# A change to a kernel

A Trainium2 kernel in raw Bass for eight cores. Each change is traced through the code before it is run; then its result is given, and at the end why.

## The inputs

From the reference program:

~~~python
kernel_name = 'mk_recurrent_d1_jaxref_2048_06e6ce'
~~~

The reference program's inputs, by name, type and shape, before any split over the cores:

~~~text
L0_attn_x: float32 [4, 4096, 2048]
L0_attn_Wq: float32 [2048, 2048]
L0_attn_Wk: float32 [2048, 2048]
L0_attn_Wv: float32 [2048, 2048]
L0_attn_Wo: float32 [2048, 2048]
L0_ffn_shared_w1: float32 [2, 2048, 1408]
L0_ffn_shared_b1: float32 [2, 1408]
L0_ffn_shared_w2: float32 [2, 1408, 2048]
L0_ffn_shared_b2: float32 [2, 2048]
L0_ffn_routed_w1: float32 [16, 2048, 1408]
L0_ffn_routed_b1: float32 [16, 1408]
L0_ffn_routed_w2: float32 [16, 1408, 2048]
L0_ffn_routed_b2: float32 [16, 2048]
L0_ffn_centroids: float32 [16, 2048]
L0_ffn_bias: float32 [16]
~~~

## The kernel

This version passes the check below. Parts that the changes do not touch are left out, as marked.

~~~python
import numpy as np
import ml_dtypes
from contextlib import ExitStack
import concourse.bass as bass
import concourse.mybir as mybir
from concourse.bass_utils import run_bass_kernel_spmd
F32 = mybir.dt.float32
BF16 = mybir.dt.bfloat16
I32 = mybir.dt.int32
AF = mybir.ActivationFunctionType
ALU = mybir.AluOpType
AX = mybir.AxisListType
D = 2048
DC = 16
T = 2048
HALO = 512
TK = 2560
NT = 16
NTA = 20
H = 16
DH = 128
FF = 1408
FCN = 11
NE = 18
NR = 16
KR = 4
SCALE = float(128 ** -0.5)
EPS = 1e-5
BT = 128
NBK = (T * KR + NR * (BT - 1)) // BT
# ... lines 31 to 36 stand in the diff
    def __init__(self, nc, ctx):
        self.nc, self.ctx = nc, ctx
        self.h = {}
        self.c = {}
    def sem(self, name):
        if name not in self.h:
            self.h[name] = self.ctx.enter_context(self.nc.semaphore(name))
            self.c[name] = 0
        return self.h[name]
    def inc(self, name, instr, k):
        instr.then_inc(self.sem(name), k)
        self.c[name] += k
    def n(self, name):
        return self.c.get(name, 0)
def bc(ap, dims):
    return bass.AP(ap.tensor, ap.offset, [list(ap.ap[0])] + [list(d) for d in dims])
def build_program():
    nc = bass.Bass("TRN2", target_bir_lowering=False)
    x_own = nc.dram_tensor("x_own", [T, D], F32, kind="ExternalInput").ap()
    x_halo = nc.dram_tensor("x_halo", [HALO, D], F32, kind="ExternalInput").ap()
# ... lines 57 to 65 stand in the diff
    b2h = nc.dram_tensor("b2h", [NE, D], F32, kind="ExternalInput").ap()
    cenh = nc.dram_tensor("cenT", [128, DC * 16], F32, kind="ExternalInput").ap()
    gbh = nc.dram_tensor("gbias", [1, 16], F32, kind="ExternalInput").ap()
    cosh = nc.dram_tensor("cosf", [128, TK], F32, kind="ExternalInput").ap()
    sinh = nc.dram_tensor("sinf", [128, TK], F32, kind="ExternalInput").ap()
    p128h = nc.dram_tensor("p128", [128, 128], F32, kind="ExternalInput").ap()
    idh = nc.dram_tensor("iden", [128, 128], F32, kind="ExternalInput").ap()
    maskh = nc.dram_tensor("masksb", [128, 25 * 128], F32, kind="ExternalInput").ap()
    uph = nc.dram_tensor("upper", [128, 128], F32, kind="ExternalInput").ap()
    rch = nc.dram_tensor("rconst", [128, 16 + NK + NBK + 1], F32, kind="ExternalInput").ap()
    tokh = nc.dram_tensor("tokid", [128, NT], I32, kind="ExternalInput").ap()
    outh = nc.dram_tensor("out", [T, D], F32, kind="ExternalOutput").ap()
    qt_d = nc.dram_tensor("qt_d", [NT * 128, H * 128], BF16, kind="Internal").ap()
    kt_d = nc.dram_tensor("kt_d", [NTA * 128, H * 128], BF16, kind="Internal").ap()
    v_d = nc.dram_tensor("v_d", [TK, D], BF16, kind="Internal").ap()
    s_d = nc.dram_tensor("s_d", [T, D], BF16, kind="Internal").ap()
    xnr_d = nc.dram_tensor("xnr_d", [T, D], BF16, kind="Internal").ap()
# ... lines 83 to 91 stand in the diff
    L = Ledger(nc, gctx)
    PH = L.sem("ph")
    pno = [0]
    idenb = gctx.enter_context(nc.sbuf_tensor("idenb", [128, 128], BF16))
    p128b = gctx.enter_context(nc.sbuf_tensor("p128b", [128, 128], BF16))
    stats = gctx.enter_context(nc.sbuf_tensor("stats", [128, NTA, 2], F32))
    ones2 = gctx.enter_context(nc.sbuf_tensor("ones2", [128, 128], BF16))
    gate = gctx.enter_context(nc.sbuf_tensor("gate", [128, KR, NT], F32))
    slot_i = gctx.enter_context(nc.sbuf_tensor("slot_i", [128, KR, NT], I32))
    epsb = gctx.enter_context(nc.sbuf_tensor("epsb", [128, 1], F32))
    sF = ExitStack()
# ... lines 103 to 108 stand in the diff
    sA = ExitStack()
    xnT = sA.enter_context(nc.sbuf_tensor("xnT", [128, DC, T], BF16))
    sB = ExitStack()
    xnTh = sB.enter_context(nc.sbuf_tensor("xnTh", [128, DC, HALO], BF16))
    cosf = sB.enter_context(nc.sbuf_tensor("cosf_s", [128, TK], F32))
    sinf = sB.enter_context(nc.sbuf_tensor("sinf_s", [128, TK], F32))
    sC = ExitStack()
    iden32 = sC.enter_context(nc.sbuf_tensor("iden32", [128, 128], F32))
    cenT = sC.enter_context(nc.sbuf_tensor("cenT_s", [128, DC, 16], F32))
    ones1 = sC.enter_context(nc.sbuf_tensor("ones1", [1, 128], F32))
    gbias = sC.enter_context(nc.sbuf_tensor("gbias_s", [1, 16], F32))
    bplane = sC.enter_context(nc.sbuf_tensor("bplane", [128, 16], F32))
    upb = sC.enter_context(nc.sbuf_tensor("upb", [128, 128], BF16))
    rcon = sC.enter_context(nc.sbuf_tensor("rcon", [128, 16 + NK + NBK + 1], F32))
    tokid = sC.enter_context(nc.sbuf_tensor("tokid_s", [128, NT], I32))
    sgr = sC.enter_context(nc.sbuf_tensor("sgr", [128, NT, 16], F32))
    block = gctx.enter_context(nc.Block())
    def barrier(names):
        pno[0] += 1
        @block.sync
        def _(sy):
            for s in names:
                sy.wait_ge(L.sem(s), L.n(s))
            sy.sem_inc(PH, 1)
# ... lines 133 to 148 stand in the diff
        p128s = p0.enter_context(nc.sbuf_tensor("p128s", [128, 128], F32))
        ups = p0.enter_context(nc.sbuf_tensor("ups", [128, 128], F32))
        psbp = p0.enter_context(nc.psum_tensor("psbp", [128, 16], F32))
        @block.sync
        def _(sy):
            for dst, src in [(iden32, idh), (gbias, gbh), (b232, b2h), (p128s, p128h),
                             (ups, uph), (rcon, rch), (tokid, tokh)]:
                i = sy.dma_start(out=dst[:], in_=src)
                L.inc("c_dma", i, 16)
            i = sy.dma_start(out=cenT[:], in_=cenh.rearrange("p (dc j) -> p dc j", dc=DC))
            L.inc("c_dma", i, 16)
            for j in range(2):
                i = sy.dma_start(out=b1s[:, j, :], in_=b1t[j * 128:(j + 1) * 128, :])
                L.inc("c_dma", i, 16)
        @block.gpsimd
        def _(g):
            g.wait_ge(L.sem("c_dma"), L.n("c_dma"))
            g.memset(ones1[:], 1.0)
            g.memset(ones2[:], 1.0)
            g.memset(GTb[:], 1.0)
            g.memset(epsb[:], EPS)
            g.tensor_copy(out=idenb[:], in_=iden32[:])
# ... lines 171 to 185 left out
    def xnT_sl(tt, dc, lo=0, hi=128):
        if tt < 4:
            return xnTh[:, dc, tt * 128 + lo:tt * 128 + hi]
        return xnT[:, dc, (tt - 4) * 128 + lo:(tt - 4) * 128 + hi]
    def xnT_grp(dc, g):
        if g == 0:
            return xnTh[:, dc, :]
        return xnT[:, dc, (g - 1) * 512:g * 512]
    with ExitStack() as p1:
        xb = [p1.enter_context(nc.sbuf_tensor(f"xb{i}", [128, D], F32)) for i in range(3)]
        xn32 = [p1.enter_context(nc.sbuf_tensor(f"xn32_{i}", [128, D], F32)) for i in range(3)]
        xnT32 = [p1.enter_context(nc.sbuf_tensor(f"xnT32_{i}", [128, DC, 128], F32))
# ... lines 198 to 204 left out
        def _(sy):
            prol(sy)
            for tt in range(NTA):
                if tt >= 3:
                    sy.wait_ge(L.sem("p1_xn"), tt - 2)
                src = x_halo[tt * 128:(tt + 1) * 128, :] if tt < 4 else \
                    x_own[(tt - 4) * 128:(tt - 3) * 128, :]
                i = sy.dma_start(out=xb[tt % 3][:], in_=src)
                L.inc(f"p1_xd{tt % 3}", i, 16)
        @block.gpsimd
        def _(g):
            prol(g)
            for ot in range(NT):
# ... lines 218 to 224 left out
                precast(g, min(ot, PC_LN), min(ot + 1, PC_LN))
        @block.scalar
        def _(s):
            prol(s)
            def evacuate(tt):
# ... lines 230 to 233 left out
                for b in range(4):
                    s.wait_ge(L.sem("p1_tr"), 4 * tt + b + 1)
                    dst = xnT32[ot % 2][:, 4 * b:4 * b + 4, :] if ot >= 0 else \
                        xnTh[:, 4 * b:4 * b + 4, tt * 128:(tt + 1) * 128]
                    i = s.copy(out=dst, in_=pst[b][:])
# ... lines 239 to 253 left out
        def _(v):
            prol(v)
            def normalise(tt):
# ... lines 257 to 259 left out
                v.drain()
# ... lines 261 to 265 left out
                i = v.tensor_scalar(out=xn32[tt % 3][:], in0=xb[tt % 3][:],
                                    scalar1=stats[:, tt, 0:1], scalar2=stats[:, tt, 1:2],
                                    op0=ALU.subtract, op1=ALU.mult)
                L.inc("p1_xn", i, 1)
            for tt in range(NTA):
# ... lines 271 to 273 left out
                v.drain()
# ... lines 275 to 280 left out
            v.drain()
            normalise(NTA - 1)
        @block.tensor
        def _(t):
            prol(t)
            def emit_scores(ot):
                t.wait_ge(L.sem("p1_ev"), 4 * (ot + 5))
                for dc in range(DC):
                    i = t.matmul(pssc[:, ot, 0:16], xnT32[ot % 2][:, dc, :], cenT[:, dc, :],
                                 start=(dc == 0), stop=(dc == DC - 1))
                L.inc("p1_scm", i, 1)
            for tt in range(NTA):
                t.wait_ge(L.sem("p1_xn"), tt + 1)
                for b in range(4):
                    if tt >= 1:
                        t.wait_ge(L.sem("p1_ev"), 4 * (tt - 1) + b + 1)
                    for q in range(4):
                        dc = 4 * b + q
                        i = t.transpose(out=pst[b][:, q, :],
                                        in_=xn32[tt % 3][:, dc * 128:(dc + 1) * 128],
# ... lines 301 to 308 left out
    wvb = [pv.enter_context(nc.sbuf_tensor(f"wvb{i}", [128, DC, 512], BF16)) for i in range(2)]
    def load_wv(g_, do):
        for q in range(2):
            i = g_.dma_start(out=wvb[do % 2][:, q * 8:(q + 1) * 8, :],
                             in_=bass.AP(wvT.tensor, q * 8 * 128 * D + do * 512,
                                         [[D, 128], [128 * D, 8], [1, 512]]))
            L.inc(f"v_wd{do % 2}", i, 16)
    with ExitStack() as p2:
        wbf = [p2.enter_context(nc.sbuf_tensor(f"wbf{i}", [128, DC, 128], BF16)) for i in range(4)]
# ... lines 318 to 337 left out
        for gi, (ck, g, part) in enumerate(groups):
            lastg[ck] = gi
            firstg.setdefault(ck, gi)
        def grp_meta(gi):
            ck, g, part = groups[gi]
            h = ck if part == 0 else ck - 16
            if part == 0:
                off = HALO + g * 512
                dst = qt_d
                scale = SCALE
                rhs_g = g + 1
            else:
                off = g * 512
                dst = kt_d
                scale = 1.0
                rhs_g = g
            return ck, h, g, off, dst, scale, rhs_g
        def emit_qw(g_, gi):
            ck, h, g, off, dst, scale, rhs_g = grp_meta(gi)
            g_.wait_ge(L.sem("p2_rt"), gi + 1)
            t0 = off if dst is kt_d else g * 512
            dsta = bass.AP(dst.tensor, (t0 // 128) * 128 * (H * 128) + h * 128,
                           [[H * 128, 128], [128 * H * 128, 4], [1, 128]])
            i = g_.dma_start(out=dsta,
# ... lines 362 to 373 left out
        def _(g_):
            prol(g_)
            for ck in range(NCK):
                if ck >= 4:
                    g_.wait_ge(L.sem("p2_mm"), lastg[ck - 4] + 1)
                i = g_.dma_start(out=wbf[ck % 4][:].rearrange("p dc f -> p (dc f)"),
                                 in_=wqk[chunks[ck] * 128:(chunks[ck] + 1) * 128, :])
                L.inc(f"p2_wd{ck % 4}", i, 16)
                n0, n1 = (ck * (PC_QK - PC_LN) // NCK, (ck + 1) * (PC_QK - PC_LN) // NCK)
                precast(g_, PC_LN + n0, PC_LN + n1)
                if ck >= NCK - 2:
                    load_wv(g_, ck - NCK + 2)
        @block.tensor
        def _(t):
            prol(t)
            for gi in range(len(groups)):
                ck, h, g, off, dst, scale, rhs_g = grp_meta(gi)
# ... lines 391 to 395 left out
                for dc in range(DC):
                    i = t.matmul(psq[gi % 2][:], wbf[ck % 4][:, dc, :],
                                 xnT_grp(dc, rhs_g), start=(dc == 0), stop=(dc == 15))
# ... lines 399 to 413 left out
        def _(s):
            prol(s)
            for gi in range(len(groups)):
                ck, h, g, off, dst, scale, rhs_g = grp_meta(gi)
# ... lines 418 to 428 left out
        def rope_finish(v, j):
            _, _, _, off, _, _, _ = grp_meta(j)
            v.wait_ge(L.sem("p2_sh"), j + 1)
            i = v.tensor_tensor(out=t2b[:], in0=pshf[j % 2][:],
                                in1=sinf[:, off:off + 512], op=ALU.mult)
            L.inc("p2_t2", i, 1)
            v.wait_ge(L.sem("p2_ea"), j + 1)
            v.tensor_tensor(out=t1b[0][:], in0=qa32[j % 2][:],
                            in1=cosf[:, off:off + 512], op=ALU.mult)
            v.drain()
            if j >= 2:
                v.wait_ge(L.sem(f"p2_qw{j % 2}"), 16 * ((j - 2) // 2 + 1))
            i = v.tensor_tensor(out=qstg[j % 2][:], in0=t1b[0][:],
                                in1=t2b[:], op=ALU.add)
            L.inc("p2_rt", i, 1)
            v.drain()
# ... lines 445 to 454 left out
    with pv as pr:
        def r3(name, dt=F32):
            return pr.enter_context(nc.sbuf_tensor(name, [128, NT, 16], dt))
# ... lines 458 to 482 left out
        eb = pr.enter_context(nc.sbuf_tensor("eb", [128, NBK], F32))
        chg = pr.enter_context(nc.sbuf_tensor("chg", [128, NBK], F32))
        bidf = pr.enter_context(nc.sbuf_tensor("bidf", [128, NBK], F32))
        widf = pr.enter_context(nc.sbuf_tensor("widf", [128, NBK], F32))
        bidx = pr.enter_context(nc.sbuf_tensor("bidx", [128, NBK], I32))
        zer = pr.enter_context(nc.sbuf_tensor("zer", [128, NSLOT // 128], I32))
# ... lines 489 to 496 left out
        pcol = rcon[:, 16 + NK + NBK:17 + NK + NBK]
        @block.vector
        def _(v):
            prol(v)
            v.tensor_tensor(out=sc[:], in0=sgr[:], in1=bc(bplane[:], [[0, NT], [1, 16]]),
                            op=ALU.add)
            v.drain()
            for r in range(KR):
                src = sc if r == 0 else cur[(r - 1) % 2]
                v.reduce_max(out=mr[:, r, :], in_=src[:], axis=AX.X)
                v.drain()
                v.tensor_tensor(out=eq[:], in0=src[:], in1=bc(mr[:, r, :], [[1, NT], [0, 16]]),
                                op=ALU.is_equal)
                v.drain()
                v.tensor_tensor(out=cand[:], in0=eq[:], in1=rev_b, op=ALU.mult)
                v.drain()
                v.reduce_max(out=mi[:], in_=cand[:], axis=AX.X)
                v.drain()
                v.tensor_tensor(out=oh[r][:], in0=cand[:], in1=bc(mi[:], [[1, NT], [0, 16]]),
                                op=ALU.is_equal)
                v.drain()
                if r < KR - 1:
                    v.scalar_tensor_tensor(out=cur[r % 2][:], in0=oh[r][:], scalar=-3e38,
                                           in1=src[:], op0=ALU.mult, op1=ALU.add)
                    v.drain()
            v.tensor_tensor(out=mk0[:], in0=oh[0][:], in1=oh[1][:], op=ALU.add)
            v.tensor_tensor(out=mk1[:], in0=oh[2][:], in1=oh[3][:], op=ALU.add)
            v.drain()
            i = v.tensor_tensor(out=mkb[:], in0=mk0[:], in1=mk1[:], op=ALU.add)
            L.inc("r_mk", i, 1)
            v.tensor_tensor(out=mkf[:], in0=mk0[:], in1=mk1[:], op=ALU.add)
            v.tensor_tensor(out=ms[0][:], in0=mr[:, 0, :], in1=mr[:, 1, :], op=ALU.add)
            v.drain()
            v.tensor_tensor(out=ms[1][:], in0=ms[0][:], in1=mr[:, 2, :], op=ALU.add)
            v.drain()
            v.tensor_tensor(out=ms[0][:], in0=ms[1][:], in1=mr[:, 3, :], op=ALU.add)
            v.drain()
            v.tensor_single_scalar(out=ms[1][:], in_=ms[0][:], scalar=1e-8, op=ALU.max)
            v.drain()
            v.reciprocal(out=rec[:], in_=ms[1][:])
            v.drain()
            v.tensor_tensor(out=gate[:], in0=mr[:], in1=bc(rec[:], [[0, KR], [1, NT]]),
                            op=ALU.mult)
            v.tensor_tensor(out=tmp3[:], in0=sc[:], in1=mkf[:], op=ALU.mult)
            v.drain()
            i = v.tensor_tensor(out=gm[:], in0=tmp3[:], in1=bc(rec[:], [[1, NT], [0, 16]]),
                                op=ALU.mult)
# ... lines 544 to 547 left out
            v.drain()
            for t_ in range(1, NT):
                v.tensor_tensor(out=off[:, t_, :], in0=off[:, t_ - 1, :],
                                in1=tot_s[:, t_ - 1, :], op=ALU.add)
                v.drain()
            v.tensor_tensor(out=nex[:], in0=off[:, NT - 1, :], in1=tot_s[:, NT - 1, :],
                            op=ALU.add)
            v.drain()
            v.tensor_tensor(out=bcmp[:], in0=bc(nex[:], [[1, 16], [0, NK]]), in1=kio_b,
                            op=ALU.is_gt)
            v.drain()
            v.reduce_sum(out=blk[:], in_=bcmp[:], axis=AX.X)
            v.drain()
            v.tensor_copy(out=cum[0][:], in_=blk[:])
            v.drain()
            for k in range(4):
                st = 1 << k
                a, b = cum[k % 2], cum[(k + 1) % 2]
                v.tensor_tensor(out=b[:, st:], in0=a[:, st:], in1=a[:, :16 - st], op=ALU.add)
                v.tensor_copy(out=b[:, :st], in_=a[:, :st])
                v.drain()
            v.tensor_tensor(out=base[:], in0=cum[0][:], in1=blk[:], op=ALU.subtract)
            v.tensor_tensor(out=slot[:], in0=pspre[:], in1=off[:], op=ALU.add)
            v.tensor_tensor(out=ecmp[:], in0=bc(cum[0][:], [[0, NBK], [1, 16]]), in1=bio_b,
                            op=ALU.is_le)
            v.drain()
            v.scalar_tensor_tensor(out=tmp3[:], in0=bc(base[:], [[0, NT], [1, 16]]),
                                   scalar=float(BT), in1=slot[:], op0=ALU.mult, op1=ALU.add)
            v.reduce_sum(out=eb[:], in_=ecmp[:], axis=AX.X)
            v.drain()
            for r in range(KR):
                v.tensor_tensor(out=oh[r][:], in0=oh[r][:], in1=tmp3[:], op=ALU.mult)
            v.drain()
            for r in range(KR):
                v.reduce_sum(out=slf[:, r, :], in_=oh[r][:], axis=AX.X)
            v.drain()
            i = v.tensor_copy(out=slot_i[:], in_=slf[:])
            L.inc("r_sl", i, 1)
            v.tensor_single_scalar(out=widf[:], in_=eb[:], scalar=float(NR - 1), op=ALU.min)
            v.drain()
            v.memset(chg[:, 0:1], 1.0)
            v.tensor_tensor(out=chg[:, 1:], in0=widf[:, 1:], in1=widf[:, :NBK - 1],
                            op=ALU.not_equal)
            v.tensor_scalar(out=bidf[:], in0=widf[:], scalar1=128.0, scalar2=pcol,
                            op0=ALU.mult, op1=ALU.add)
# ... lines 593 to 598 stand in the diff
            v.tensor_single_scalar(out=widf[:], in_=eb[:], scalar=SKIP, op=ALU.add)
            v.drain()
            i = v.tensor_copy(out=widx[:], in_=widf[:])
            L.inc("r_wi", i, 1)
        def prefix_counts(t):
            t.wait_ge(L.sem("r_mk"), 1)
            i = t.matmul(pspre[:].rearrange("p t e -> p (t e)"), upb[:],
                         mkb[:].rearrange("p t e -> p (t e)"), start=True, stop=True)
            L.inc("r_pre", i, 1)
            i = t.matmul(pstot[:].rearrange("p t e -> p (t e)"), ones2[:],
                         mkb[:].rearrange("p t e -> p (t e)"), start=True, stop=True)
            L.inc("r_pre", i, 1)
        def gates_T(t, q4):
            if q4 == 0:
                t.wait_ge(L.sem("r_gm"), 1)
            for k in range(4):
                i = t.transpose(out=psgt[:, k * 128:(k + 1) * 128],
                                in_=gm[:, q4 * 4 + k, :], identity=iden32[:])
            L.inc("r_gt", i, 1)
        @block.tensor
        def _(t):
            prol(t)
            for gv in range(4 * NTA):
                do, tt = divmod(gv, NTA)
                if tt == 0:
                    t.wait_ge(L.sem(f"v_wd{do % 2}"), 32 * (do // 2 + 1))
# ... lines 625 to 632 left out
                for dc in range(DC):
                    i = t.matmul(psv[gv % 3][:], xnT_sl(tt, dc), wvb[do % 2][:, dc, :],
                                 start=(dc == 0), stop=(dc == DC - 1))
# ... lines 636 to 651 left out
        def _(g):
# ... lines 653 to 660 left out
            for r in range(KR):
                for t_ in range(NT):
                    i = g.indirect_dma_start(
                        out=inv_d,
                        out_offset=bass.IndirectOffsetOnAxis(ap=slot_i[:, r, t_:t_ + 1], axis=0),
                        in_=tokid[:, t_:t_ + 1], in_offset=None)
# ... lines 667 to 669 left out
            precast(g, PC_QK, PC_V)
# ... lines 671 to 673 left out
            for k in range(NBK):
                i = g.indirect_dma_start(
                    out=b1r[:, k, :], out_offset=None, in_=b1rt,
                    in_offset=bass.IndirectOffsetOnAxis(ap=bidx[:, k:k + 1], axis=0))
                L.inc("r_b1", i, 16)
        @block.sync
        def _(sy):
            prol(sy)
            for j in range(NT // 2):
                i = sy.dma_start(
                    out=xnT_d[j * 128:(j + 1) * 128, :].rearrange("p (dc t) -> p dc t", dc=DC),
                    in_=xnT[:, :, j * 256:(j + 1) * 256])
                L.inc("v_xt", i, 16)
            for gv in range(4 * NTA):
                do, tt = divmod(gv, NTA)
                sy.wait_ge(L.sem("v_ev"), gv + 1)
                i = sy.dma_start(out=v_d[tt * 128:(tt + 1) * 128, do * 512:(do + 1) * 512],
# ... lines 691 to 703 left out
    wb1 = [sW.enter_context(nc.sbuf_tensor(f"wb1_{g}", [128, DC, 128 * (hi - lo)], BF16))
           for g, (lo, hi) in enumerate(W1G)]
    with ExitStack() as p4:
# ... lines 707 to 728 left out
        def _(sy):
# ... lines 730 to 742 left out
            def store(e):
                qt, do = divmod(e, 4)
                sy.wait_ge(L.sem("a_sev"), e + 1)
                i = sy.dma_start(out=s_d[qt * 128:(qt + 1) * 128, do * 512:(do + 1) * 512],
                                 in_=sst[e % 3][:])
                L.inc(f"a_st{e % 3}", i, 16)
            load_q(0)
            for kt in range(6):
                load_kv(kt)
            load_q(1)
            for u in range(NU + WLAG + 4):
                qt, i16 = divmod(u, 16)
                if i16 == 4 and 1 <= qt < NT:
                    if qt + 5 < NTA:
                        load_kv(qt + 5)
                    if qt + 1 < NT:
                        load_q(qt + 1)
                w = u - WLAG - 2
                if w >= 0 and w % 4 == 3 and w < NU:
                    store(w // 4)
        @block.gpsimd
        def _(g_):
            prol(g_)
            i = g_.dma_start(out=masks[:].rearrange("p a t -> p (a t)"), in_=maskh)
            L.inc("a_mk", i, 16)
            for h in range(H):
                i = g_.dma_start(out=wo_s[:, h, :], in_=woT[h * 128:(h + 1) * 128, :])
                L.inc("a_wo", i, 16)
# ... lines 771 to 780 stand in the diff
        def ntb_a(n):
            return n - ntb_v(n)
        @block.tensor
        def _(t):
            prol(t)
            def scores(u):
                qt, h = divmod(u, H)
                if h == 0:
                    for kt in range(qt, qt + 5):
                        t.wait_ge(L.sem(f"a_kv{kt % 6}"), 32 * (kt // 6 + 1))
                    t.wait_ge(L.sem(f"a_q{qt % 2}"), 16 * (qt // 2 + 1))
                if u >= 2:
                    t.wait_ge(L.sem("a_ex"), u - 1)
                for d in range(5):
                    t.matmul(pss[u % 2][:, d * 128:(d + 1) * 128],
                             qts[qt % 2][:, h * 128:(h + 1) * 128],
                             kts[(qt + d) % 6][:, h * 128:(h + 1) * 128],
                             start=(d == 0 or d == 4), stop=False)
                dlist = range(5) if qt < 4 else (0, 4)
                tc = min(qt, 4)
                for d in dlist:
                    last_b0 = (d == max(x for x in dlist if x < 4))
# ... lines 803 to 827 left out
            def project(w):
                qt, i16 = divmod(w, 16)
                do, q4 = divmod(i16, 4)
# ... lines 831 to 836 left out
                for h2 in range(4 * q4, 4 * q4 + 4):
                    i = t.matmul(psw[:], aoT[qt % 2][:, h2, :], wo_s[:, h2, do * 512:(do + 1) * 512],
# ... lines 839 to 851 left out
        def _(v):
            prol(v)
            for u in range(NU + WLAG):
                if u < NU:
                    v.wait_ge(L.sem("a_smm"), u + 1)
                    i = v.reduce_max(out=negm[u % 2][:], in_=pss[u % 2][:, 0:640],
                                     axis=AX.X, negate=True)
# ... lines 859 to 867 left out
                if 0 <= j < NU:
                    v.wait_ge(L.sem("a_ex"), j + 1)
                    v.reciprocal(out=rcx[j % 2][:], in_=smx[j % 2][:])
                    v.drain()
                    if j >= 2:
                        v.wait_ge(L.sem("a_tmm"), j - 1)
                    i = v.tensor_single_scalar(out=pan[j % 2][:], in_=pa[j % 2][:],
                                               scalar=rcx[j % 2][:, 0:1], op=ALU.mult)
# ... lines 876 to 909 left out
                    L.inc("a_ex", i, 1)
        barrier(["a_st0", "a_st1", "a_st2", "a_sev", "a_aoe", "a_avm", "a_wmm"])
    NS5 = 2 * NT // 2
    NALL = NBK + NS5
    with ExitStack() as p5:
        def buf(name, shape, dt):
            return p5.enter_context(nc.sbuf_tensor(name, shape, dt))
        wb2 = [buf(f"wb2_{do}", [128, FCN, 512], BF16) for do in range(4)]
        hT = buf("hT", [128, FCN, 256], BF16)
        xgT = buf("xgT", [128, DC, 128], BF16)
        xt5 = buf("xt5", [128, DC, 256], BF16)
        row2 = [buf(f"row2_{i}", [128, D], BF16) for i in range(2)]
        row4 = [buf(f"row4_{i}", [128, D], F32) for i in range(2)]
        acc = [buf(f"acc{i}", [128, D], F32) for i in range(4)]
        yg = [buf(f"yg{i}", [128, D], F32) for i in range(3)]
        nmr = buf("nmr", [128, NT], F32)
        xg, s5 = row2[0], row2
        ystg, x5 = row4, row4
        psh = [p5.enter_context(nc.psum_tensor(f"psh{i}", [128, 512], F32)) for i in range(3)]
        psy = [p5.enter_context(nc.psum_tensor(f"psy{i}", [128, 512], F32)) for i in range(3)]
        psx = [p5.enter_context(nc.psum_tensor(f"psx{i}", [128, 8, 128], BF16)) for i in range(2)]
# ... lines 931 to 944 stand in the diff
                i = g_.indirect_dma_start(
                    out=xg[:], out_offset=None, in_=xnr_d,
                    in_offset=bass.IndirectOffsetOnAxis(ap=inv_s[:, k:k + 1], axis=0))
                L.inc("p5_xg", i, 16)
            def load_w1(n, g):
                if n >= 1:
                    g_.wait_ge(L.sem("p5_hmm"), FCN * (n - 1) + W1G[g][1])
                dst = wb1[g][:].rearrange("p dc f -> p (dc f)")
                if n < NBK:
# ... lines 954 to 960 stand in the diff
                L.inc(f"p5_w1d{g}", i, 16)
            def load_w2(n, do):
                if n >= 1:
                    per = 1 if n <= NBK else 2
                    g_.wait_ge(L.sem("p5_ymm"), nymm(n - 1) + per * (do + 1))
                dst = wb2[do][:].rearrange("p fc d -> p (fc d)")
                if n < NBK:
# ... lines 968 to 974 stand in the diff
                L.inc(f"p5_w2d{do}", i, 16)
            def gather(p, i_, r):
                z = yg_of(p, i_, r)
                if z >= 3:
                    g_.wait_ge(L.sem("f_yu"), z - 2)
                i = g_.indirect_dma_start(
                    out=yg[z % 3][:], out_offset=None, in_=y_d,
                    in_offset=bass.IndirectOffsetOnAxis(ap=slot_i[:, r, i_:i_ + 1], axis=0))
                L.inc(f"f_yg{z % 3}", i, 16)
            load_x(0)
            for n in range(NALL):
                m = n - NBK
                if m < 0 or m % (NS5 // 2) == 0:
                    if n >= 1:
                        for g in range(4):
                            load_w1(n, g)
                    if n + 1 < NBK:
                        load_x(n + 1)
                    for do in range(4):
                        load_w2(n, do)
                if m == 0:
                    for q in range(2):
                        g_.wait_ge(L.sem(f"p5_yst{q}"), 16 * len(range(q, NBK, 2)))
                if m >= 0:
                    p, j = divmod(m, NS5 // 2)
                    for i_ in (2 * j, 2 * j + 1):
                        for r in ((0, 1, 2) if p == 0 else (3,)):
                            gather(p, i_, r)
        @block.tensor
        def _(t):
            prol(t)
            def gather_T(k):
                t.wait_ge(L.sem("p5_xg"), 16 * (k + 1))
                for q in range(2):
                    u = 2 * k + q
                    if u >= 2:
                        t.wait_ge(L.sem("p5_te"), u - 1)
                    for d8 in range(8):
                        dc = q * 8 + d8
                        i = t.transpose(out=psx[q][:, d8, :], in_=xg[:, dc * 128:(dc + 1) * 128],
                                        identity=idenb[:])
                    L.inc("p5_tr", i, 1)
            gather_T(0)
            for n in range(NALL):
                m = n - NBK
                width = 128 if m < 0 else 256
                for g, (lo, hi) in enumerate(W1G):
                    t.wait_ge(L.sem(f"p5_w1d{g}"), 16 * wload(n))
                    for fc in range(lo, hi):
                        gh = n * FCN + fc
                        if gh >= 3:
                            t.wait_ge(L.sem("p5_hev"), gh - 2)
                        if fc == 0:
# ... lines 1028 to 1031 left out
                        for dc in range(DC):
                            i = t.matmul(psh[gh % 3][:, :width],
                                         wb1[g][:, dc, (fc - lo) * 128:(fc - lo + 1) * 128],
                                         xgT[:, dc, :] if m < 0 else xt5[:, dc, :],
                                         start=(dc == 0), stop=(dc == DC - 1))
# ... lines 1037 to 1039 left out
                t.wait_ge(L.sem("p5_hev"), FCN * (n + 1))
                for do in range(4):
                    t.wait_ge(L.sem(f"p5_w2d{do}"), 16 * wload(n))
                    for hf in range(width // 128):
                        gy = nymm(n) + do * (width // 128) + hf
                        if gy >= 3:
                            t.wait_ge(L.sem("p5_yev"), gy - 2)
                        bias2 = 0 <= m < NS5 // 2
                        for fc in range(FCN):
                            i = t.matmul(psy[gy % 3][:], hT[:, fc, hf * 128:(hf + 1) * 128],
                                         wb2[do][:, fc, :], start=(fc == 0),
                                         stop=(fc == FCN - 1 and not bias2))
                        if bias2:
                            tok0 = m * 256 + hf * 128
                            i = t.matmul(psy[gy % 3][:], GTb[:, tok0:tok0 + 128],
                                         b2b[:, do * 512:(do + 1) * 512],
# ... lines 1056 to 1058 left out
        def _(s):
            prol(s)
            def silu(i_):
                s.wait_ge(L.sem("p5_yev"), nymm(NBK + NS5 // 2 + i_ // 2 + 1))
# ... lines 1063 to 1065 left out
            for n in range(NALL):
                m = n - NBK
                width = 128 if m < 0 else 256
                for fc in range(FCN):
                    if fc == 2 and m > NS5 // 2:
                        for i_ in (2 * (m - 1 - NS5 // 2), 2 * (m - 1 - NS5 // 2) + 1):
                            silu(i_)
                    gh = n * FCN + fc
                    s.wait_ge(L.sem("p5_hmm"), gh + 1)
                    bias = b1r[:, n, fc:fc + 1] if m < 0 else \
                        b1s[:, m // (NS5 // 2), fc:fc + 1]
                    i = s.activation(out=hT[:, fc, :width], in_=psh[gh % 3][:, :width],
# ... lines 1078 to 1082 left out
        def _(v):
            prol(v)
            v.scalar_tensor_tensor(out=nmr[:], in0=stats[:, 4:, 0], scalar=-1.0,
                                   in1=stats[:, 4:, 1], op0=ALU.mult, op1=ALU.mult)
# ... lines 1087 to 1092 left out
            for n in range(NBK):
                if n + 1 < NBK:
                    copy_xT(n + 1)
                for do in range(4):
                    gy = 4 * n + do
                    v.wait_ge(L.sem("p5_ymm"), gy + 1)
                    if n >= 2 and do == 0:
                        v.wait_ge(L.sem(f"p5_yst{n % 2}"), 16 * (n // 2))
                    i = v.tensor_copy(out=ystg[n % 2][:, do * 512:(do + 1) * 512],
                                      in_=psy[gy % 3][:])
                    L.inc("p5_yev", i, 1)
            def add_routed(p, i_, r):
# ... lines 1105 to 1107 left out
                if r == 0:
                    i = v.tensor_single_scalar(out=a[:], in_=yg[z % 3][:],
                                               scalar=gate[:, r, i_:i_ + 1], op=ALU.mult)
                else:
                    i = v.scalar_tensor_tensor(out=a[:], in0=yg[z % 3][:],
                                               scalar=gate[:, r, i_:i_ + 1], in1=a[:],
                                               op0=ALU.mult, op1=ALU.add)
                L.inc("f_yu", i, 1)
                v.drain()
            def finish(i_):
# ... lines 1118 to 1120 left out
                v.tensor_tensor(out=a[:], in0=a[:], in1=s5[i_ % 2][:], op=ALU.mult)
                v.drain()
                v.wait_ge(L.sem(f"f_x{i_ % 2}"), 16 * (NT // 2 + i_ // 2 + 1))
                i = v.tensor_tensor(out=a[:], in0=a[:], in1=x5[i_ % 2][:], op=ALU.add)
                L.inc("f_fin", i, 1)
            for m in range(NS5):
                p, j = divmod(m, NS5 // 2)
                for i_ in (2 * j, 2 * j + 1):
                    if p == 0:
# ... lines 1130 to 1134 left out
                        i = v.scalar_tensor_tensor(out=acc[i_ % 4][:], in0=x5[i_ % 2][:],
                                                   scalar=stats[:, i_ + 4, 1:2],
                                                   in1=acc[i_ % 4][:],
                                                   op0=ALU.mult, op1=ALU.add)
# ... lines 1139 to 1145 left out
                v.drain()
                for do in range(4):
                    for hf in range(2):
                        gy = nymm(NBK + m) + 2 * do + hf
                        v.wait_ge(L.sem("p5_ymm"), gy + 1)
                        a = acc[(2 * j + hf) % 4][:, do * 512:(do + 1) * 512]
                        i = v.tensor_tensor(out=a, in0=psy[gy % 3][:], in1=a, op=ALU.add)
# ... lines 1153 to 1156 left out
        def _(sy):
            prol(sy)
            def load_xt(m):
                j = m % (NS5 // 2)
                if m >= 1:
                    sy.wait_ge(L.sem("p5_hmm"), FCN * (NBK + m))
                i = sy.dma_start(out=xt5[:].rearrange("p dc t -> p (dc t)"),
# ... lines 1164 to 1205 left out
            for m in range(NS5):
                p, j = divmod(m, NS5 // 2)
                if m + 1 < NS5:
                    load_xt(m + 1)
                if p == 0:
                    if j + 1 < NS5 // 2:
# ... lines 1212 to 1218 left out
                else:
# ... lines 1220 to 1224 left out
                    if j + 1 < NS5 // 2:
# ... lines 1226 to 1232 left out
    sF.close()
    gctx.close()
    return nc
def _host_constants(hf):
# ... lines 1237 to 1262 left out
    masksb = masks.reshape(128, 25 * 128)
    return cosf, sinf, masksb
def _expert_tables(w1, w2, b1):
    a1 = w1.reshape(NE, DC, 128, FF).transpose(0, 2, 1, 3)
    w1t = [np.ascontiguousarray(a1[:, :, :, lo * 128:hi * 128]).reshape(WROWS, -1)
           for lo, hi in W1G]
    a2 = w2.reshape(NE, FCN, 128, D).transpose(0, 2, 1, 3)
    w2t = [np.ascontiguousarray(a2[:, :, :, do * 512:(do + 1) * 512]).reshape(WROWS, -1)
           for do in range(4)]
    b1t = np.ascontiguousarray(b1.reshape(NE, FCN, 128).transpose(0, 2, 1)).reshape(WROWS, FCN)
    return w1t, w2t, b1t
def _route_constants():
    p = np.arange(128)
    upper = (p[:, None] < p[None, :]).astype(np.float32)
    rconst = np.zeros((128, 16 + NK + NBK + 1), np.float32)
    rconst[:, 0:16] = 16 - np.arange(16)
    rconst[:, 16:16 + NK] = BT * np.arange(NK)
    rconst[:, 16 + NK:16 + NK + NBK] = np.arange(NBK)
    rconst[:, 16 + NK + NBK] = p
    tokid = (p[:, None] + 128 * np.arange(NT)[None, :]).astype(np.int32)
    return upper, rconst, tokid
def prep_inputs(L0_attn_x, L0_attn_Wq, L0_attn_Wk, L0_attn_Wv, L0_attn_Wo,
                L0_ffn_shared_w1, L0_ffn_shared_b1, L0_ffn_shared_w2, L0_ffn_shared_b2,
                L0_ffn_routed_w1, L0_ffn_routed_b1, L0_ffn_routed_w2, L0_ffn_routed_b2,
                L0_ffn_centroids, L0_ffn_bias):
    x = np.ascontiguousarray(np.asarray(L0_attn_x, dtype=np.float32))
    wqk = np.concatenate([np.asarray(L0_attn_Wq, np.float32), np.asarray(L0_attn_Wk, np.float32)])
    wqk = np.ascontiguousarray(wqk.reshape(2 * H, 128, DC, 128).transpose(0, 3, 2, 1)
                               .reshape(2 * H * 128, DC * 128))
    wvT = np.ascontiguousarray(np.asarray(L0_attn_Wv, np.float32).T)
    woT = np.ascontiguousarray(np.asarray(L0_attn_Wo, np.float32).T)
    w1 = np.concatenate([np.asarray(L0_ffn_shared_w1, np.float32),
                         np.asarray(L0_ffn_routed_w1, np.float32)], 0)
    w2 = np.concatenate([np.asarray(L0_ffn_shared_w2, np.float32),
                         np.asarray(L0_ffn_routed_w2, np.float32)], 0)
# ... lines 1298 to 1303 stand in the diff
    cenT = np.ascontiguousarray(cen.T.reshape(DC, 128, 16).transpose(1, 0, 2)
                                .reshape(128, DC * 16))
    gbias = np.ascontiguousarray(np.asarray(L0_ffn_bias, np.float32).reshape(1, 16))
    p128 = np.zeros((128, 128), np.float32)
    for i in range(64):
        p128[2 * i, 2 * i + 1] = 1.0
        p128[2 * i + 1, 2 * i] = 1.0
    iden = np.eye(128, dtype=np.float32)
    upper, rconst, tokid = _route_constants()
    consts = {hf: _host_constants(hf) for hf in range(2)}
    in_maps = []
    for c in range(8):
        b, hf = divmod(c, 2)
        P0 = hf * 2048
        cosf, sinf, masksb = consts[hf]
        x_own = np.ascontiguousarray(x[b, P0:P0 + T])
        x_halo = np.ascontiguousarray(x[b, P0 - HALO:P0]) if hf == 1 else \
            np.zeros((HALO, D), np.float32)
        m = dict(x_own=x_own, x_halo=x_halo, wqk=wqk, wvT=wvT, woT=woT,
# ... lines 1323 to 1330 stand in the diff
    in_maps = prep_inputs(**inputs)
    nc = build_program()
    res = run_bass_kernel_spmd(nc, in_maps, core_ids=list(range(8)))
    out = np.empty((4, 4096, D), np.float32)
    for c in range(8):
        b, hf = divmod(c, 2)
        out[b, hf * 2048:(hf + 1) * 2048] = res.results[c]["out"]
    return out
~~~

## The check

Each version is built for the chip and then run in the instruction-level simulator with its race detector on. The run must end, and the outputs must be finite and agree with the reference within bounds. A version can fail by a data race, a semaphore race, a deadlock, NaN or inf, wrong values, a read of memory that it has not written, or a refusal by the build. The simulator fills memory that was never written with NaN and refuses most reads of bytes that still belong to an earlier tile. The race detector takes semaphore waits and drains, with what follows from them, as order. Queue order serves between TensorE's matmuls and transposes, except in the row-tile case below; on another engine it does not order a compute instruction's write after an earlier compute instruction's read, whatever the distance. It also counts as data races, when nothing orders them, two engines on one PSUM bank and 32-partition quadrant, reads included; two matmuls from different row tiles of one tiling mode into one bank and quadrant; and two Pool instructions in which different Q7 cores both read or both write the same 16 partitions, the cores being counted from each operand's start partition. A wait on an engine's compute instruction covers its earlier compute instructions. Most reads of SBUF or PSUM bytes last written under another tensor's name are refused, padding included.

## Change 1, to the kernel above

~~~diff
--- before.py
+++ after.py
@@ -31,6 +31,7 @@
 NSLOT = NBK * BT
 NK = T // BT
 SKIP = 65536.0
+KP = 9
 WROWS = NE * 128
 W1G = [(0, 3), (3, 6), (6, 9), (9, 11)]
 class Ledger:
@@ -57,9 +58,13 @@
     wqk = nc.dram_tensor("wqk", [2 * H * 128, DC * 128], F32, kind="ExternalInput").ap()
     wvT = nc.dram_tensor("wvT", [D, D], F32, kind="ExternalInput").ap()
     woT = nc.dram_tensor("woT", [D, D], F32, kind="ExternalInput").ap()
-    w1t = [nc.dram_tensor(f"w1t{g}", [WROWS, DC * 128 * (hi - lo)], F32, kind="ExternalInput").ap()
+    w1t = [nc.dram_tensor(f"w1t{g}", [256, DC * 128 * (hi - lo)], F32, kind="ExternalInput").ap()
            for g, (lo, hi) in enumerate(W1G)]
-    w2t = [nc.dram_tensor(f"w2t{do}", [WROWS, FCN * 512], F32, kind="ExternalInput").ap()
+    w2t = [nc.dram_tensor(f"w2t{do}", [256, FCN * 512], F32, kind="ExternalInput").ap()
+           for do in range(4)]
+    w1r = [nc.dram_tensor(f"w1r{g}", [NR * 128, DC * 128 * (hi - lo)], F32,
+                          kind="ExternalInput").ap() for g, (lo, hi) in enumerate(W1G)]
+    w2r = [nc.dram_tensor(f"w2r{do}", [NR * 128, FCN * 512], F32, kind="ExternalInput").ap()
            for do in range(4)]
     b1t = nc.dram_tensor("b1t", [2 * 128, FCN], F32, kind="ExternalInput").ap()
     b1rt = nc.dram_tensor("b1rt", [NR * 128, FCN], F32, kind="ExternalInput").ap()
@@ -83,9 +88,9 @@
     inv_d = nc.dram_tensor("inv_d", [NSLOT, 1], I32, kind="Internal").ap()
     acc_d = nc.dram_tensor("acc_d", [T, D], F32, kind="Internal").ap()
     xnT_d = nc.dram_tensor("xnT_d", [NT // 2 * 128, DC * 256], BF16, kind="Internal").ap()
-    w1c = [nc.dram_tensor(f"w1c{g}", [NR * 128, DC * 128 * (hi - lo)], BF16, kind="Internal").ap()
+    w1c = [nc.dram_tensor(f"w1c{g}", [KP * 128, DC * 128 * (hi - lo)], BF16, kind="Internal").ap()
            for g, (lo, hi) in enumerate(W1G)]
-    w2c = [nc.dram_tensor(f"w2c{do}", [NR * 128, FCN * 512], BF16, kind="Internal").ap()
+    w2c = [nc.dram_tensor(f"w2c{do}", [KP * 128, FCN * 512], BF16, kind="Internal").ap()
            for do in range(4)]
     y_d = nc.dram_tensor("y_d", [NSLOT, D], F32, kind="Internal").ap()
     gctx = ExitStack()
@@ -103,6 +108,7 @@
     b1s = sF.enter_context(nc.sbuf_tensor("b1s", [128, 2, FCN], F32))
     b1r = sF.enter_context(nc.sbuf_tensor("b1r", [128, NBK, FCN], F32))
     widx = sF.enter_context(nc.sbuf_tensor("widx", [128, NBK], I32))
+    widr = sF.enter_context(nc.sbuf_tensor("widr", [128, NBK], I32))
     inv_s = sF.enter_context(nc.sbuf_tensor("inv_s", [128, NSLOT // 128], I32))
     GTb = sF.enter_context(nc.sbuf_tensor("GTb", [NE, T], BF16))
     b2b = sF.enter_context(nc.sbuf_tensor("b2b", [NE, D], BF16))
@@ -133,16 +139,16 @@
         L.c["ph"] += 1
     def prol(eng):
         eng.wait_ge(PH, pno[0])
-    NPC = NR * 8
-    PC_LN, PC_QK, PC_V = 12, 52, 60
+    NPC = KP * 8
+    PC_LN, PC_QK, PC_V = (7, 36, 40)
     def precast(g_, lo, hi):
         for pc in range(lo, min(hi, NPC)):
             if pc >= 4:
                 g_.wait_ge(L.sem(f"pc{pc % 4}"), 16 * (pc // 4))
             e, c = divmod(pc, 8)
-            src, dst = (w1t[c], w1c[c]) if c < 4 else (w2t[c - 4], w2c[c - 4])
+            src, dst = (w1r[c], w1c[c]) if c < 4 else (w2r[c - 4], w2c[c - 4])
             i = g_.dma_start(out=dst[e * 128:(e + 1) * 128, :],
-                             in_=src[(2 + e) * 128:(3 + e) * 128, :])
+                             in_=src[(NR - 1 - e) * 128:(NR - e) * 128, :])
             L.inc(f"pc{pc % 4}", i, 16)
     with ExitStack() as p0:
         b232 = p0.enter_context(nc.sbuf_tensor("b232", [NE, D], F32))
@@ -593,6 +599,17 @@
             v.drain()
             i = v.tensor_copy(out=bidx[:], in_=bidf[:])
             L.inc("r_bi", i, 1)
+            v.tensor_scalar(out=widf[:], in0=widf[:], scalar1=float(NR - 1), scalar2=-128.0,
+                            op0=ALU.subtract, op1=ALU.mult)
+            v.drain()
+            v.tensor_scalar(out=widf[:], in0=widf[:], scalar1=pcol, scalar2=SKIP,
+                            op0=ALU.add, op1=ALU.add)
+            v.drain()
+            v.scalar_tensor_tensor(out=eb[:], in0=chg[:], scalar=-SKIP, in1=widf[:],
+                                   op0=ALU.mult, op1=ALU.add)
+            v.drain()
+            v.tensor_copy(out=widr[:], in_=eb[:])
+            v.drain()
             v.scalar_tensor_tensor(out=eb[:], in0=chg[:], scalar=-SKIP, in1=bidf[:],
                                    op0=ALU.mult, op1=ALU.add)
             v.drain()
@@ -771,10 +788,21 @@
             precast(g_, PC_V, NPC)
             for q in range(4):
                 g_.wait_ge(L.sem(f"pc{q}"), L.n(f"pc{q}"))
+            row_c = g_.alloc_register("row_c4")
+            g_.reg_mov(row_c, KP * 128 - 1)
+            row_r = g_.alloc_register("row_r4")
+            g_.reg_mov(row_r, (NR - KP) * 128 - 1)
             for g in range(4):
+                dst = wb1[g][:].rearrange("p dc f -> p (dc f)")
                 i = g_.indirect_dma_start(
-                    out=wb1[g][:].rearrange("p dc f -> p (dc f)"), out_offset=None, in_=w1c[g],
-                    in_offset=bass.IndirectOffsetOnAxis(ap=widx[:, 0:1], axis=0))
+                    out=dst, out_offset=None, in_=w1c[g],
+                    in_offset=bass.IndirectOffsetOnAxis(ap=widx[:, 0:1], axis=0),
+                    bounds_check=row_c, oob_is_err=False)
+                L.inc(f"p5_w1d{g}", i, 16)
+                i = g_.indirect_dma_start(
+                    out=dst, out_offset=None, in_=w1r[g],
+                    in_offset=bass.IndirectOffsetOnAxis(ap=widr[:, 0:1], axis=0),
+                    bounds_check=row_r, oob_is_err=False)
                 L.inc(f"p5_w1d{g}", i, 16)
         def ntb_v(n):
             return (n + 2) // 3
@@ -931,14 +959,16 @@
         def nymm(n):
             return 4 * min(n, NBK) + 8 * max(n - NBK, 0)
         def wload(n):
-            return n + 1 if n < NBK else NBK + 1 + (n - NBK) // (NS5 // 2)
+            return 2 * (n + 1) if n < NBK else 2 * NBK + 1 + (n - NBK) // (NS5 // 2)
         def yg_of(p, i, r):
             return 3 * i + r if p == 0 else 3 * NT + i
         @block.gpsimd
         def _(g_):
             prol(g_)
-            last_row = g_.alloc_register("last_row")
-            g_.reg_mov(last_row, NR * 128 - 1)
+            row_c = g_.alloc_register("row_c")
+            g_.reg_mov(row_c, KP * 128 - 1)
+            row_r = g_.alloc_register("row_r")
+            g_.reg_mov(row_r, (NR - KP) * 128 - 1)
             def load_x(k):
                 if k >= 1:
                     g_.wait_ge(L.sem("p5_tr"), 2 * k)
@@ -954,7 +984,12 @@
                     i = g_.indirect_dma_start(
                         out=dst, out_offset=None, in_=w1c[g],
                         in_offset=bass.IndirectOffsetOnAxis(ap=widx[:, n:n + 1], axis=0),
-                        bounds_check=last_row, oob_is_err=False)
+                        bounds_check=row_c, oob_is_err=False)
+                    L.inc(f"p5_w1d{g}", i, 16)
+                    i = g_.indirect_dma_start(
+                        out=dst, out_offset=None, in_=w1r[g],
+                        in_offset=bass.IndirectOffsetOnAxis(ap=widr[:, n:n + 1], axis=0),
+                        bounds_check=row_r, oob_is_err=False)
                 else:
                     e = (n - NBK) // (NS5 // 2)
                     i = g_.dma_start(out=dst, in_=w1t[g][e * 128:(e + 1) * 128, :])
@@ -968,7 +1003,12 @@
                     i = g_.indirect_dma_start(
                         out=dst, out_offset=None, in_=w2c[do],
                         in_offset=bass.IndirectOffsetOnAxis(ap=widx[:, n:n + 1], axis=0),
-                        bounds_check=last_row, oob_is_err=False)
+                        bounds_check=row_c, oob_is_err=False)
+                    L.inc(f"p5_w2d{do}", i, 16)
+                    i = g_.indirect_dma_start(
+                        out=dst, out_offset=None, in_=w2r[do],
+                        in_offset=bass.IndirectOffsetOnAxis(ap=widr[:, n:n + 1], axis=0),
+                        bounds_check=row_r, oob_is_err=False)
                 else:
                     e = (n - NBK) // (NS5 // 2)
                     i = g_.dma_start(out=dst, in_=w2t[do][e * 128:(e + 1) * 128, :])
@@ -1298,6 +1338,8 @@
     b1 = np.concatenate([np.asarray(L0_ffn_shared_b1, np.float32),
                          np.asarray(L0_ffn_routed_b1, np.float32)], 0)
     w1t, w2t, b1t = _expert_tables(w1, w2, b1)
+    w1r, w2r = [[np.ascontiguousarray(w[256:].reshape(NR, 128, -1)[::-1]).reshape(NR * 128, -1)
+                 for w in ws] for ws in (w1t, w2t)]
     b2h = np.ascontiguousarray(np.concatenate([np.asarray(L0_ffn_routed_b2, np.float32),
                                                np.asarray(L0_ffn_shared_b2, np.float32)], 0))
     cen = np.asarray(L0_ffn_centroids, np.float32)
@@ -1323,8 +1365,8 @@
                  b1t=b1t[:256], b1rt=b1t[256:], b2h=b2h, cenT=cenT, gbias=gbias, cosf=cosf, sinf=sinf,
                  p128=p128, iden=iden, masksb=masksb, upper=upper, rconst=rconst, tokid=tokid)
         for g in range(4):
-            m[f"w1t{g}"] = w1t[g]
-            m[f"w2t{g}"] = w2t[g]
+            m[f"w1t{g}"], m[f"w1r{g}"] = w1t[g][:256], w1r[g]
+            m[f"w2t{g}"], m[f"w2r{g}"] = w2t[g][:256], w2r[g]
         in_maps.append(m)
     return in_maps
 def kernel(**inputs):
~~~

### Trace

1. The diff, hunk by hunk:
- `KP = 9` is new.
- `w1t`/`w2t` shrink to 256 rows; F32 inputs `w1r`/`w2r` with `NR * 128` = 2048 rows are new.
- `w1c`/`w2c` shrink to 1152 rows.
- `widr` [128, NBK] I32 joins `sF`.
- `NPC` becomes 72, the cut points (7, 36, 40), and `precast` reads `w1r`/`w2r` from the far end.
- The routing vector block computes `widr` through `widf` and `eb`.
- Attention phase: two bounded gathers per `wb1[g]`, with registers `row_c4` and `row_r4`.
- `wload` becomes `2 * (n + 1)` for routed blocks; registers `row_c`, `row_r`.
- `load_w1` and `load_w2` issue two gathers each for `n < NBK`.
- Host: builds `w1r`/`w2r`, slices `w1t`/`w2t`.

2. Host layout. `w[256:].reshape(NR, 128, -1)[::-1]` puts expert 15 - j in block j. `m[f"w1t{g}"]` gets rows 0 to 255, the two shared experts, and the shared loads use `e*128` with e = 0 or 1, so 256 rows suffice. Shapes match the declarations.

3. Does `precast` put the right expert at the right cached row? It copies `src[(NR - 1 - e) * 128:(NR - e) * 128]` to `dst[e*128...]`. For e = 0 it reads block 15, which is expert 0; for e = 4, block 11, expert 4; for e = 8, block 7, expert 8. The largest piece is 71, giving e = 8 and c = 7, so the last rows are 1024 to 1151, inside 1152. The cache holds experts 0 to 8 in natural order.

4. Are all 72 pieces made, once each? The LN phase covers 0 to 6 through `min(ot, 7)`. The QK phase covers 7 to 35, the integer cuts telescoping over NCK. The V phase covers 36 to 39, and `precast(g_, PC_V, NPC)` covers 40 to 71. Each `pc{q}` receives 18 increments, 288. Piece 4 waits for 16, piece 71 for 16*17 = 272, which is all 17 previous pieces of that slot. The final loop waits on `L.n` = 288 for each, before any read of `w1c`. The cache is therefore complete before its first gather.

5. The new vector arithmetic. On entry `widf` = min(eb, 15), and `bidf` = 128*wid + p. The first op gives (wid - 15) * -128 = 128*(15 - wid). The next adds `pcol` and SKIP, at most 65536 + 1920 + 127, exact in fp32. Then `eb` = -SKIP*chg + widf. With chg = 1 and wid = 0 this is 1920 + p; with wid = 9, 768 + p; with wid = 15, p. With chg = 0 it is at least 65536.
Operands: `pcol` is a [128, 1] fp32 column and the other scalar an immediate, legal on VectorE.

6. Are these ops ordered among themselves? The `v.drain()` before the `bidx` copy already covers the `chg` and `bidf` reads of `widf`, so the in-place write is safe; it is elementwise on identical patterns. A drain stands after each following op. `tensor_copy(out=widr, in_=eb)` reads `eb`, is drained, and only then does the old `scalar_tensor_tensor` overwrite `eb` with the `widx` intermediate. `bidf` and `chg` stay intact. The later `widf` write follows drains too. `widr` precedes the instruction that increments `r_wi`, so any wait on that count covers it, a wait covering the engine's earlier instructions. The phase barrier's left-out list cannot be inspected, but `widx` is published by the same increment and gathered by the same phase.

7. Do the two bounds select exactly one source? `row_c` = 1151 admits `widx` = 128*wid + p for wid up to 8 (8*128 + 127 = 1151). `row_r` = 7*128 - 1 = 895 admits `widr` when 15 - wid <= 6, so wid >= 9 (6*128 + 127 = 895). Wid 8 gives `widr` 896 and up, rejected on every partition; wid 9 gives `widx` 1152 and up, rejected. `w1r` block 15 - wid holds expert wid. Exactly one gather writes when chg = 1, none when chg = 0. Block 0 has `chg[:, 0:1]` = 1, so no weight buffer starts unwritten.

8. Do the pair of gathers into the same `wb1[g]` race? Nothing waits between them, and the Trainium skill's DMA page says two DMAs are not ordered by the queue. An overlap of declared destinations is real: both name all 128 partitions. By step 7 the actual written rows are disjoint: one writes everything, the other drops every row. A detector counting whole declared destinations would flag this. Against that, the routing phase issues 64 scatters with `out=inv_d`, and the printed part of the loop holds no wait between them, although lines 667 to 669 are left out. On those lines accesses would be judged by the rows actually addressed. The suspicion closes by the values, with a residue on how skipped rows are recorded.

9. Semaphore counts. In attention, each `p5_w1d{g}` gets 32 for n = 0. `t.wait_ge(p5_w1d, 16 * wload(0))` = 32. For n = 1 the wait is 64; for n = 78 (NBK = 10224 // 128 = 79) it is 16*158 = 2528. Shared expert 0 waits 16*159, expert 1 16*160, each with one plain DMA added. `p5_w2d` starts at `load_w2(0, do)` and also gets two per n. Each wait is the full sum of all issued increments. Can load n + 1 fill it early? `load_w1(n)` waits `p5_hmm` >= 11*(n-1) + hi, matmuls that follow the previous full wait. No mixing is possible, and that wait also orders the overwrite after the reads.

10. Is the new gather legal? It reads F32 `w1r` into BF16 `wb1`, a cast while gathering. The Trainium skill's DMA page ties both casts and indirect DMAs to GpSimd (SWDGE), and this is issued there. It does not spell out the two combined, so a builder refusal remains a small unknown. Values round to bf16 the same as in the cache's plain casting DMA.

11. Space. `widr` adds 79*4 = 316 bytes. The FFN phase comes to 190016 bytes for `p5` with `wb1`, about 12700 for `sF`, and about 1450 global, near 204200 against about 212800. The attention total cannot be formed from the printed lines, and growth is small. Register names differ between phases (`row_c4`, `row_c`).

12. Weighing: indices, bounds, counts and drains all agree. The riskiest access is the unordered pair of gathers into `wb1[g]`/`wb2[do]`, closed by the complementary `bounds_check=row_c` and `bounds_check=row_r`. The forecast is a pass, with a data race as the main alternative.

Verdict before the run: it passes the check (chance of passing: 77 in 100).

### Result

The version failed with a data race.

~~~text
RaceCondition: Single-core race (core 0)
WRITE(wb1_0) without proper synchronization with prior op WRITE(wb1_0) that updates p5_w1d0 to 16, but this WRITE only waited on p5_w1d0 >= 0. Both are SDMA packets (numbered per (queue, engine) ring, over the whole run, in the order their producers registered them): prior is packets on SWDGE queue 0 (qPoolDynamic) engines 0,1,2,3,4,5,6,7,8,9,10,11,12,13,14,15 (#289 on engine 0); current is packets on SWDGE queue 0 (qPoolDynamic) engines 0,1,2,3,4,5,6,7,8,9,10,11,12,13,14,15 (#290 on engine 0): same ring (engine 0), but no packet from #289 up to (not including) #290 carries DMB or WB, and a bi [cut]
Prior Instruction I-9397 :  PL DMACopy out=[dt.bfloat16@wb1_0_set:[[6144, 128], [1, 6144]]] in=[dt.bfloat16@w1c0_set:[[6144, 1152], [1, 6144]], dt.int32@widx_set:[[79, 128], [1, 1]], R[Pool_row_c4]] queue=qPoolDynamic mode=Copy oob_is_err=False cce_op=AluOpType.bypass single_packet=False ant_dge_precooked=False  update:S[p5_w1d0]+=16
Current Instruction I-9398 :  PL DMACopy out=[dt.bfloat16@wb1_0_set:[[6144, 128], [1, 6144]]] in=[dt.float32@w1r0_set:[[6144, 2048], [1, 6144]], dt.int32@widr_set:[[79, 128], [1, 1]], R[Pool_row_r4]] queue=qPoolDynamic mode=Copy oob_is_err=False cce_op=AluOpType.bypass single_packet=False ant_dge_precooked=False  update:S[p5_w1d0]+=16
~~~

## Trying a fix

Step 8 of the trace names this pair but clears it by row values. The message, cut after "and a bi", pairs I-9397, the attention-phase gather from `w1c[g]` (packets #289), with I-9398, the added gather from `w1r[g]` (#290). Both declare all 128 partitions of `wb1_0`. The first raises `p5_w1d0` to 16, while the second had waited only for 0; queue order does not order two writes. That the bounds keep complementary rows does not satisfy the detector. The added second gathers in `load_w1` and `load_w2` repeat the slip. A repair must order the second write after the first one's completion. A Pool wait between the two gathers does so with existing semaphores; TensorE's wait comes after both, too late. Both sources and both bounds stay.

~~~diff
--- before.py
+++ after.py
@@ -800,4 +800,5 @@
                     bounds_check=row_c, oob_is_err=False)
                 L.inc(f"p5_w1d{g}", i, 16)
+                g_.wait_ge(L.sem(f"p5_w1d{g}"), L.n(f"p5_w1d{g}"))
                 i = g_.indirect_dma_start(
                     out=dst, out_offset=None, in_=w1r[g],
@@ -987,4 +988,5 @@
                         bounds_check=row_c, oob_is_err=False)
                     L.inc(f"p5_w1d{g}", i, 16)
+                    g_.wait_ge(L.sem(f"p5_w1d{g}"), L.n(f"p5_w1d{g}"))
                     i = g_.indirect_dma_start(
                         out=dst, out_offset=None, in_=w1r[g],
@@ -1006,4 +1008,5 @@
                         bounds_check=row_c, oob_is_err=False)
                     L.inc(f"p5_w2d{do}", i, 16)
+                    g_.wait_ge(L.sem(f"p5_w2d{do}"), L.n(f"p5_w2d{do}"))
                     i = g_.indirect_dma_start(
                         out=dst, out_offset=None, in_=w2r[do],
~~~

After the first gather `L.n` is 32n + 16, so each wait covers that gather and everything before it on its semaphore. The second gather's increment follows the wait, and TensorE still waits for 32(n + 1). Pool waits only for its own issued DMAs, so no deadlock arises, and no space is added. The remaining risk is a hidden fault in the casting gather, the row bounds or a left-out line; these look consistent, so a pass is likely. Chance of passing: 86 in 100.

The patched version passed the check.

The run confirms that one Pool wait between each pair of gathers satisfies the detector; the patched version was not run on a chip. The wait supplies real order, so the reported fault is cured and both sources stay. Given up is the overlap of each pair: Pool issues nothing further until the first gather lands. The three waits passed together; none was tested alone. The printed lines show no other pair of gathers into the same slice of one tile without a wait. The 64 scatters to `inv_d` also share a declared destination, but their loop runs into lines 667 to 669, which are left out, so it cannot be settled from the print why they pass.

## Why change 1 failed

The message reports two DMA writes, each with the whole of `wb1_0` as its direct output. The second needs a semaphore wait that covers the first one's full count before it is issued, because one ring does not order a write after a write. Before the change each load was a single gather, and the wait on `p5_hmm` or `p5_ymm` stood before the next.

On a chip the `row_c`/`row_r` bounds make the pair complementary: if a dropped row writes nothing, as the kernel's reuse of weights when `chg` is 0 already needs, the bytes never collide. By the code, then, likely only the checker objects; not run on a chip.

The trace in hindsight. Step 8 reached the pair and asked the right question, then closed it wrongly. That "one writes everything, the other drops every row" is true where `chg` is 1; the false sentence is "The suspicion closes by the values". It assumed that the detector judges these gathers by the rows kept at run time. Step 12 repeats the error when it calls the pair "closed by the complementary" bounds. Its support was the 64 scatters to `inv_d`, an analogy resting partly on lines left out, so it could not bear that weight. The printed code showed two whole-tile outputs with no wait between, and the skill page that step 8 itself cited denies queue order. That was enough to forecast a data race.

Step 9's "No mixing is possible" holds for the consumer, which waits for the full sum, but it passed over the missing wait between the two producers. Its counts hold, and the patched version keeps them: 32 for block 0, 64 for block 1, 2528 for block 78. The 72 precast pieces and the bounds 1151 and 895 also recount correctly. Step 10's doubt about casting while gathering is answered for the build and the simulator: the patched version keeps those gathers and passes.

To carry over. When one load becomes two bounds-checked gathers into the same tile, look for a semaphore wait between the two; complementary indices keep the values right but are not order to this race detector.
